# A change to a kernel

A Trainium2 kernel in Tile for eight cores. Each change is traced through the code before it is run; then its result is given, and at the end why.

## The inputs

From the reference program:

~~~python
kernel_name = 'mk_macaron_d1_jaxref_r2_a7ff87'
~~~

The reference program's inputs, by name, type and shape, before any split over the cores:

~~~text
L0_attn_x: bfloat16 [1, 4096, 1024]
L0_attn_W_in: bfloat16 [2048, 1024]
L0_attn_conv_w: bfloat16 [1024, 4]
L0_attn_conv_b: bfloat16 [1024]
L0_attn_W_xproj: bfloat16 [96, 1024]
L0_attn_W_dt: bfloat16 [1024, 64]
L0_attn_b_dt: bfloat16 [1024]
L0_attn_A_log: bfloat16 [1024, 16]
L0_attn_Dskip: bfloat16 [1024]
L0_attn_W_out: bfloat16 [1024, 1024]
L0_ffn_weight: bfloat16 [1024, 1024]
L0_ffn_bias: bfloat16 [1024]
~~~

## The kernel

This version passes the check below. Lines that stand in the diff are not repeated here, as marked.

~~~python
# ... lines 1 to 12 stand in the diff
ALU = mybir.AluOpType
AF = mybir.ActivationFunctionType
AX = mybir.AxisListType
P = 128
D = 1024
KB = D // P
NST = 16
NCH = 4
CT = 1024
GROUP = [list(range(8))]
LN_EPS = 1e-5
W_EPS = 1e-10
# ... lines 25 to 30 stand in the diff
        "L0_attn_W_dt": (ch, None),
        "L0_attn_b_dt": (ch,),
        "L0_attn_A_log": (ch, None),
        "L0_attn_Dskip": (ch,),
    }
def kernel(tc, ins, outs):
    nc = tc.nc
    ins = {k: v[tuple(slice(None) for _ in v.shape)] for k, v in ins.items()}
    outs = [o[tuple(slice(None) for _ in o.shape)] for o in outs]
    pid = nc.sync.partition_id()
# ... lines 41 to 84 stand in the diff
            if w == 1:
# ... lines 86 to 402 stand in the diff
~~~

## The check

Each version is built for the chip and then run in the instruction-level simulator with its race detector on. The run must end, and the outputs must be finite and agree with the reference within bounds. A version can fail by a data race, a semaphore race, a deadlock, NaN or inf, wrong values, a read of memory that it has not written, or a refusal by the build. The simulator fills memory that was never written with NaN and refuses most reads of bytes that still belong to an earlier tile. Tile gives a tile its slot at its first write; tiles of one tag take their slots in the order in which the code first writes them, while other ready work may be reordered; a deadlock over slots is found when the kernel is built.

## Change 1, to the kernel above

~~~diff
--- before.py
+++ after.py
@@ -1,12 +1,8 @@
+from contextlib import ExitStack
 import concourse.bass as bass
 import concourse.tile as tile
 from concourse import mybir
 from concourse.masks import make_identity
-from concourse.kernels.custom_comms.mesh import (
-    tile_mesh_allgather_device,
-    tile_mesh_reducescatter_device,
-    tile_mesh_alltoall_device,
-)
 F32 = mybir.dt.float32
 BF16 = mybir.dt.bfloat16
 F16 = mybir.dt.float16
@@ -25,6 +21,9 @@
 def input_shard_spec():
     ch = ("core_a", "core_b", "hbm")
     return {
+        "L0_attn_W_in": (None, ch),
+        "L0_attn_W_out": (None, ch),
+        "L0_ffn_weight": (None, ch),
         "L0_attn_conv_w": (ch, None),
         "L0_attn_conv_b": (ch,),
         "L0_attn_W_xproj": (None, ch),
@@ -41,44 +40,130 @@
     x_d = ins["L0_attn_x"].rearrange("a t d -> (a t) d")
     out_d = outs[0].rearrange("a t d -> (a t) d")
     bc_d = [nc.dram_tensor(f"bc_scratch{c}", [96, CT], F16) for c in range(NCH)]
-    from contextlib import ExitStack
     with ExitStack() as es:
         const = es.enter_context(tc.tile_pool(name="const", bufs=1))
         work = es.enter_context(tc.tile_pool(name="work", bufs=2))
         stage = es.enter_context(tc.tile_pool(name="stage", bufs=4))
         scanp = es.enter_context(tc.tile_pool(name="scanp", bufs=3))
-        bcp = es.enter_context(tc.tile_pool(name="bcp", bufs=4))
-        psw = es.enter_context(tc.tile_pool(name="psw", bufs=6, space=bass.MemoryType.PSUM))
+        bcp = es.enter_context(tc.tile_pool(name="bcp", bufs=2))
+        psw = es.enter_context(tc.tile_pool(name="psw", bufs=2, space=bass.MemoryType.PSUM))
         psy = es.enter_context(tc.tile_pool(name="psy", bufs=1, space=bass.MemoryType.PSUM))
-        flip = [0]
-        def evac(out, in_):
-            flip[0] ^= 1
-            if flip[0]:
-                nc.scalar.copy(out, in_)
-            else:
-                nc.vector.tensor_copy(out, in_)
-        xt = []
-        t0 = stage.tile([P, D], BF16, name="xt", bufs=4)
-        nc.sync.dma_start(t0[:], x_d[bass.ds(pid * P, P), :])
-        xt.append(t0)
-        wfs = [bcp.tile([P, 4, D], BF16, name=f"wf{i}", tag="bc") for i in range(2)]
-        w_d = ins["L0_ffn_weight"].rearrange("(b p) i -> p b i", p=P)
-        for b in range(0, KB, 2):
-            nc.sync.dma_start(wfs[b // 4][:, b % 4 : b % 4 + 2, :], w_d[:, b : b + 2, :])
+        es.enter_context(tc.manual_schedule())
+        def bank(tag, shape=(P, 512), dtp=F32):
+            return psw.tile(list(shape), dtp, name="ps_" + tag, tag=tag)
+        open_now = [0]
+        def collective(shared_outs, body, shared_ins=(), sems=1, stream=None, gap=1):
+            while open_now[0]:
+                yield
+            open_now[0] = 1
+            with tc.collective(
+                replica_groups=GROUP, shared_outs=shared_outs, shared_ins=list(shared_ins), sems=sems, stream=stream
+            ) as cc:
+                for _ in range(gap):
+                    yield
+                body(cc)
+            open_now[0] = 0
+            yield
+        def a2a(out, in_, out_sync=None):
+            def body(cc):
+                inc = cc.remote_dma_broadcast_einops(
+                    out, in_, remote_sem=cc.sems[0], rearrange="R P S F -> S P R F"
+                )
+                cc.wait_inc(cc.sems[0], inc, acquire=[out])
+            return collective([out], body)
+        def allgather(out, in_, stream=None):
+            def body(cc):
+                inc = cc.remote_dma_broadcast_einops(
+                    out, in_, remote_sem=cc.sems[0], repeat="R P F -> S P R F"
+                )
+                cc.wait_inc(cc.sems[0], inc, acquire=[out])
+            return collective([out], body, stream=stream)
+        def drain(*gens):
+            for g in gens:
+                for _ in g:
+                    pass
+        wfn = bcp.tile([P, KB, P], BF16, name="wfn", tag="cc")
+        nc.sync.dma_start(wfn[:], ins["L0_ffn_weight"].rearrange("(b p) i -> p b i", p=P))
+        xt = [stage.tile([P, D], BF16, name="xt") for _ in range(NCH)]
+        nc.sync.dma_start(xt[0][:], x_d[bass.ds(pid * P, P), :])
+        winn = bcp.tile([P, 2 * KB, P], BF16, name="winn", tag="bb")
+        w_in = ins["L0_attn_W_in"].rearrange("(b p) i -> p b i", p=P)
+        nc.sync.dma_start(winn[:, 0:KB, :], w_in[:, 0:KB, :])
+        nc.sync.dma_start(winn[:, KB:, :], w_in[:, KB:, :])
+        won = bcp.tile([P, KB, P], BF16, name="won", tag="cc")
+        nc.sync.dma_start(won[:], ins["L0_attn_W_out"].rearrange("(b p) i -> p b i", p=P))
         for c in range(1, NCH):
-            t = stage.tile([P, D], BF16, name="xt", bufs=4)
-            nc.sync.dma_start(t[:], x_d[bass.ds(pid * P + c * CT, P), :])
-            xt.append(t)
+            nc.sync.dma_start(xt[c][:], x_d[bass.ds(pid * P + c * CT, P), :])
         ident = const.tile([P, P], BF16, name="ident")
         make_identity(nc, ident[:])
-        ident16 = const.tile([P, P], F16, name="ident16")
-        nc.vector.tensor_copy(ident16[:], ident[:])
-        nident = const.tile([P, P], BF16, name="nident")
-        nc.vector.tensor_scalar_mul(nident[:], ident[:], -1.0)
         ones = const.tile([P, P], F32, name="ones")
         nc.vector.memset(ones[:], 1.0)
         mhalf = const.tile([P, 1], F32, name="mhalf")
         nc.vector.memset(mhalf[:], -0.5)
+        ident16 = const.tile([P, P], F16, name="ident16")
+        nc.vector.tensor_copy(ident16[:], ident[:])
+        acc = const.tile([P, 1], F32, name="acc")
+        nc.vector.tensor_reduce(acc[:], wfn[:], axis=AX.XY, op=ALU.add, apply_absolute_value=True)
+        accs = const.tile([P, 8, 1], F32, name="accs")
+        drain(allgather(accs[:], acc[:]))
+        def norm(halves, scale_ap, name, dtp, tag):
+            st = work.tile([P, 2, 6], F32, name="st")
+            for h in range(2):
+                nc.vector.bn_stats(st[:, h, :], halves[h])
+            mv = work.tile([P, 2], F32, name="mv")
+            nc.vector.bn_aggr(mv[:], st[:])
+            rs = work.tile([P, 1], F32, name="rs")
+            nc.vector.tensor_scalar(rs[:], mv[:, 1:2], LN_EPS, None, ALU.add)
+            nc.gpsimd.tensor_tensor(rs[:], rs[:], mhalf[:], ALU.pow)
+            yield
+            if scale_ap is not None:
+                nc.vector.tensor_scalar(rs[:], rs[:], scale_ap, None, ALU.mult)
+            xn = work.tile([P, D], dtp, name="xn", bufs=1)
+            for h in range(2):
+                nc.vector.tensor_scalar(
+                    xn[:, h * 512 : h * 512 + 512], halves[h], mv[:, 0:1], rs[:], ALU.subtract, ALU.mult
+                )
+            yield
+            pt = bank(tag, (P, KB, P), dtp)
+            idt = ident if dtp == BF16 else ident16
+            for j in range(KB):
+                nc.tensor.transpose(pt[:, j, :], xn[:, j * P : j * P + P], idt[:])
+            yield
+            xnT = work.tile([P, KB, P], dtp, name=name)
+            nc.scalar.copy(xnT[:], pt[:])
+            return xnT
+        wfT = const.tile([P, KB, D], BF16, name="wfT")
+        winu = const.tile([P, KB, D], BF16, name="winu")
+        winz = const.tile([P, KB, D], BF16, name="winz")
+        woutT = const.tile([P, KB, D], BF16, name="woutT")
+        def transpose_shard(src, tag):
+            pt = bank("pb", (P, KB, P), BF16)
+            for j in range(KB):
+                nc.tensor.transpose(pt[:, j, :], src[:, j, :], ident[:])
+            sh_t = work.tile([P, D], BF16, name="wsh", tag=tag, bufs=1)
+            nc.scalar.copy(sh_t[:], pt[:].rearrange("p b i -> p (b i)"))
+            return sh_t
+        accp = bank("pc")
+        nc.tensor.matmul(accp[:, :8], ones[:], accs[:, :, 0], start=True, stop=True)
+        tot = const.tile([P, 1], F32, name="tot")
+        nc.vector.tensor_reduce(tot[:], accp[:, :8], axis=AX.X, op=ALU.add)
+        th = const.tile([P, 1], F32, name="th")
+        nc.vector.tensor_scalar(th[:], tot[:], 1.0 / (D * D), W_EPS, ALU.mult, ALU.add)
+        nth = const.tile([P, 1], F32, name="nth")
+        nc.vector.tensor_scalar_mul(nth[:], th[:], -0.5)
+        nc.vector.tensor_scalar_mul(th[:], th[:], 0.5)
+        tern = work.tile([P, KB, P], BF16, name="tern", tag="xnT")
+        tl = work.tile([P, KB, P], BF16, name="tl", tag="x1nT")
+        nc.vector.tensor_scalar(tl[:], wfn[:], nth[:], None, ALU.is_lt)
+        for h in range(2):
+            sl = slice(h * 4, h * 4 + 4)
+            nc.vector.scalar_tensor_tensor(tern[:, sl, :], wfn[:, sl, :], th[:, 0:1], tl[:, sl, :], ALU.is_gt, ALU.subtract)
+        sh = const.tile([P, 1], F32, name="sh")
+        nc.vector.tensor_scalar_mul(sh[:], tot[:], 0.5 / (D * D))
+        wsh = transpose_shard(tern, "x2")
+        drain(allgather(wfT[:], wsh[:], stream="w"))
+        wsh = transpose_shard(winn[:, 0:KB, :], "o")
+        drain(allgather(winu[:], wsh[:], stream="w"))
         def load_col(name, key, w=1):
             raw = const.tile([P, w], BF16, name=name + "_r")
             src = ins[key]
@@ -86,317 +171,310 @@
                 src = src.unsqueeze(1)
             nc.scalar.dma_start(raw[:], src)
             f = const.tile([P, w], F32, name=name)
-            nc.vector.tensor_copy(f[:], raw[:])
-            return f
-        cw = load_col("cw", "L0_attn_conv_w", 4)
-        cb = load_col("cb", "L0_attn_conv_b")
-        bdt = load_col("bdt", "L0_attn_b_dt")
-        alog = load_col("alog", "L0_attn_A_log", NST)
-        dsk = load_col("dsk", "L0_attn_Dskip")
-        amat = const.tile([P, NST], F32, name="amat")
-        nc.scalar.activation(amat[:], alog[:], AF.Exp)
-        nc.vector.tensor_scalar_mul(amat[:], amat[:], -1.0)
-        cdiag = const.tile([P, 4, P], BF16, name="cdiag")
-        for k in range(4):
-            nc.vector.tensor_scalar_mul(cdiag[:, k, :], ident[:], cw[:, k : k + 1])
-        ddiag = const.tile([P, P], BF16, name="ddiag")
-        nc.vector.tensor_scalar_mul(ddiag[:], ident[:], dsk[:, 0:1])
+            return raw, f
+        biasr = const.tile([P, D], BF16, name="biasr")
+        nc.vector.memset(biasr[:], 0.0)
+        nc.scalar.dma_start(biasr[0:1, :], ins["L0_ffn_bias"].unsqueeze(0))
+        e0 = const.tile([P, P], BF16, name="e0")
+        nc.vector.memset(e0[:], 0.0)
+        nc.vector.memset(e0[0:1, :], 0.5)
+        cols = {}
+        for name, key, w in (
+            ("cw", "L0_attn_conv_w", 4), ("cb", "L0_attn_conv_b", 1), ("bdt", "L0_attn_b_dt", 1),
+            ("alog", "L0_attn_A_log", NST), ("dsk", "L0_attn_Dskip", 1),
+        ):
+            cols[name] = load_col(name, key, w)
         wxn = const.tile([96, P], BF16, name="wxn")
         nc.scalar.dma_start(wxn[:], ins["L0_attn_W_xproj"])
         wdn = const.tile([P, 64], BF16, name="wdn")
         nc.scalar.dma_start(wdn[:], ins["L0_attn_W_dt"])
-        biasr = const.tile([P, D], BF16, name="biasr")
-        nc.gpsimd.memset(biasr[:], 0.0)
-        nc.scalar.dma_start(biasr[0:1, :], ins["L0_ffn_bias"].unsqueeze(0))
-        e0 = const.tile([P, P], BF16, name="e0")
-        nc.vector.memset(e0[:], 0.0)
-        nc.vector.memset(e0[0:1, :], 0.5)
-        acc = const.tile([P, KB], F32, name="acc")
-        for b in range(KB):
-            if b % 2 == 0:
-                junk = work.tile([P, D], BF16, name="junk", tag="o", bufs=1)
-                nc.scalar.activation(junk[:], wfs[b // 4][:, b % 4, :], AF.Abs, accum_out=acc[:, b : b + 1])
-            else:
-                nc.vector.tensor_reduce(
-                    acc[:, b : b + 1], wfs[b // 4][:, b % 4, :], axis=AX.X, op=ALU.add, apply_absolute_value=True
-                )
-        accp = psw.tile([P, 512], F32, name="pw")
-        nc.tensor.matmul(accp[:, :KB], ones[:], acc[:], start=True, stop=True)
-        tot = const.tile([P, 1], F32, name="tot")
-        nc.vector.tensor_reduce(tot[:], accp[:, :KB], axis=AX.X, op=ALU.add)
-        sh = const.tile([P, 1], F32, name="sh")
-        nc.vector.tensor_scalar_mul(sh[:], tot[:], 0.5 / (D * D))
-        th = const.tile([P, 1], F32, name="th")
-        nc.vector.tensor_scalar(th[:], tot[:], 1.0 / (D * D), W_EPS, ALU.mult, ALU.add)
-        nc.vector.tensor_scalar_mul(th[:], th[:], 0.5)
-        nth = const.tile([P, 1], F32, name="nth")
-        nc.vector.tensor_scalar_mul(nth[:], th[:], -1.0)
-        wfT = const.tile([P, KB, D], BF16, name="wfT")
-        for b in range(KB):
-            g = work.tile([P, D], BF16, name="tg", tag="xnT")
-            nc.vector.tensor_scalar(g[:], wfs[b // 4][:, b % 4, :], th[:], None, ALU.is_gt)
-            l = work.tile([P, D], BF16, name="tl", tag="x1nT")
-            nc.vector.tensor_scalar(l[:], wfs[b // 4][:, b % 4, :], nth[:], None, ALU.is_lt)
-            for h in range(2):
-                pt = psw.tile([P, 4, P], F32, name="pw")
-                for j in range(4):
-                    ib = h * 4 + j
-                    nc.tensor.matmul(pt[:, j, :], g[:, ib * P : ib * P + P], ident[:], start=True, stop=False)
-                    nc.tensor.matmul(pt[:, j, :], l[:, ib * P : ib * P + P], nident[:], start=False, stop=True)
-                evac(wfT[:, h * 4 : h * 4 + 4, b * P : b * P + P], pt[:])
-        winT = const.tile([P, KB, 2 * D], BF16, name="winT")
-        woutT = const.tile([P, KB, D], BF16, name="woutT")
-        def load_wT(dst, src, b0, nb):
-            for bq in range(b0, b0 + nb, 4):
-                nat = bcp.tile([P, 4, D], BF16, name="nat", tag="bc")
-                nc.sync.dma_start(
-                    nat[:], src[bq * P : bq * P + 4 * P, :].rearrange("(b p) i -> p b i", p=P)
-                )
-                for i in range(4):
-                    b = bq + i
-                    pt = psw.tile([P, KB, P], BF16, name="pw")
-                    for j in range(KB):
-                        nc.tensor.transpose(pt[:, j, :], nat[:, i, j * P : j * P + P], ident[:])
-                    evac(dst[:, :, b * P : b * P + P], pt[:])
-        def small_w():
-            pt = psw.tile([P, P], BF16, name="pw")
+        wxT = const.tile([P, 96], BF16, name="wxT")
+        wdT = const.tile([96, P], BF16, name="wdT")
+        amat = const.tile([P, NST], F32, name="amat")
+        cdiag = const.tile([P, 4, P], BF16, name="cdiag")
+        ddiag = const.tile([P, P], BF16, name="ddiag")
+        cw, cb, bdt, alog, dsk = (cols[k][1] for k in ("cw", "cb", "bdt", "alog", "dsk"))
+        def small_consts():
+            for raw, f in cols.values():
+                nc.vector.tensor_copy(f[:], raw[:])
+            nc.scalar.activation(amat[:], alog[:], AF.Exp)
+            nc.vector.tensor_scalar_mul(amat[:], amat[:], -1.0)
+            for k in range(4):
+                nc.vector.tensor_scalar_mul(cdiag[:, k, :], ident[:], cw[:, k : k + 1])
+            nc.vector.tensor_scalar_mul(ddiag[:], ident[:], dsk[:, 0:1])
+            pt = bank("pb", (P, P), BF16)
             nc.tensor.transpose(pt[:, :96], wxn[:], ident[:96, :96])
-            wxT = const.tile([P, 96], BF16, name="wxT")
             nc.scalar.copy(wxT[:], pt[:, :96])
-            pt2 = psw.tile([P, P], BF16, name="pw")
+            pt2 = bank("pb", (P, P), BF16)
             nc.tensor.transpose(pt2[:64, :], wdn[:], ident[:])
-            wdT = const.tile([96, P], BF16, name="wdT")
             nc.vector.memset(wdT[:], 0.0)
             nc.scalar.copy(wdT[:64, :], pt2[:64, :])
-            return wxT, wdT
-        def norm(halves, scale_ap, name, dtp):
-            st = work.tile([P, 2, 6], F32, name="st")
-            for h in range(2):
-                nc.vector.bn_stats(st[:, h, :], halves[h])
-            mv = work.tile([P, 2], F32, name="mv")
-            nc.vector.bn_aggr(mv[:], st[:])
-            rs = work.tile([P, 1], F32, name="rs")
-            nc.vector.tensor_scalar(rs[:], mv[:, 1:2], LN_EPS, None, ALU.add)
-            nc.gpsimd.tensor_tensor(rs[:], rs[:], mhalf[:], ALU.pow)
-            if scale_ap is not None:
-                nc.vector.tensor_scalar(rs[:], rs[:], scale_ap, None, ALU.mult)
-            xn = work.tile([P, D], dtp, name="xn", bufs=1)
-            for h in range(2):
-                nc.vector.tensor_scalar(
-                    xn[:, h * 512 : h * 512 + 512], halves[h], mv[:, 0:1], rs[:], ALU.subtract, ALU.mult
-                )
-            pt = psw.tile([P, KB, P], dtp, name="pw")
-            idt = ident if dtp == BF16 else ident16
-            for j in range(KB):
-                nc.tensor.transpose(pt[:, j, :], xn[:, j * P : j * P + P], idt[:])
-            xnT = work.tile([P, KB, P], dtp, name=name)
-            nc.scalar.copy(xnT[:], pt[:])
-            return xnT
         def halves_of(t):
             return [t[:, 0:512], t[:, 512:1024]]
-        def ffn(src, xnT, dst, after=None):
-            pss = []
-            for h in range(2):
-                sl = slice(h * 512, h * 512 + 512)
-                ps = psw.tile([P, 512], F32, name="pw")
-                nc.tensor.matmul(ps[:], e0[:], biasr[:, sl], start=True, stop=False)
-                nc.tensor.matmul(ps[:], ident[:], src[:, sl], start=False, stop=False)
+        def ffn_half(src, xnT, h, tag):
+            sl = slice(h * 512, h * 512 + 512)
+            ps = bank(tag)
+            nc.tensor.matmul(ps[:], e0[:], biasr[:, sl], start=True, stop=False)
+            nc.tensor.matmul(ps[:], ident[:], src[:, sl], start=False, stop=False)
+            for k in range(KB):
+                nc.tensor.matmul(ps[:], xnT[:, k, :], wfT[:, k, sl], start=False, stop=(k == KB - 1))
+            return ps
+        x1nTs, ubufs, zTs, ucs, dts, dtus, yps = {}, {}, {}, {}, {}, {}, {}
+        def proj_half(w, x1nT, h, tag):
+            ps = bank(tag, (P, 4, P))
+            for j in range(4):
+                ob = h * 4 + j
                 for k in range(KB):
-                    nc.tensor.matmul(ps[:], xnT[:, k, :], wfT[:, k, sl], start=False, stop=(k == KB - 1))
-                nc.scalar.copy(dst[:, sl], ps[:])
-                pss.append(ps[:])
-                if after is not None:
-                    after(h)
-            return pss
-        x1s, x1nTs, ubufs, zTs, ucs, dts, dtus = {}, {}, {}, {}, {}, {}, {}
+                    nc.tensor.matmul(
+                        ps[:, j, :], w[:, k, ob * P : ob * P + P], x1nT[:, k, :], start=(k == 0), stop=(k == KB - 1)
+                    )
+            return ps
         def stage_a(c):
-            xnT = norm(halves_of(xt[c]), sh[:, 0:1], "xnT", BF16)
-            x1 = stage.tile([P, D], BF16, name="x1")
-            pss = ffn(xt[c], xnT, x1)
-            x1s[c] = x1
-            x1nT = norm(pss, None, "x1nT", F16)
+            x1 = xt[c]
+            xnT = yield from norm(halves_of(x1), sh[:, 0:1], "xnT", BF16, "pa")
+            yield
+            pss = [ffn_half(x1, xnT, 0, "pa")]
+            yield
+            pss.append(ffn_half(x1, xnT, 1, "pa"))
+            nc.scalar.copy(x1[:, 0:512], pss[0][:])
+            yield
+            nc.scalar.copy(x1[:, 512:1024], pss[1][:])
+            x1nT = yield from norm([p[:] for p in pss], None, "x1nT", F16, "pa")
             x1nTs[c] = x1nT
             yield
             uT = work.tile([P, KB, P], F16, name="uT", bufs=1)
-            for h in range(2):
-                ps = psw.tile([P, 4, P], F32, name="pw")
-                for j in range(4):
-                    ob = h * 4 + j
-                    for k in range(KB):
-                        nc.tensor.matmul(
-                            ps[:, j, :], winT[:, k, ob * P : ob * P + P], x1nT[:, k, :],
-                            start=(k == 0), stop=(k == KB - 1),
-                        )
-                nc.scalar.copy(uT[:, h * 4 : h * 4 + 4, :], ps[:])
-                yield
+            p0 = proj_half(winu, x1nT, 0, "pa")
+            yield
+            p1 = proj_half(winu, x1nT, 1, "pa")
+            nc.scalar.copy(uT[:, 0:4, :], p0[:])
+            yield
+            nc.scalar.copy(uT[:, 4:8, :], p1[:])
             ub = work.tile([P, 16 + CT], F16, name="ub")
             ubufs[c] = ub
-            tile_mesh_alltoall_device(
-                tc, ub[:, 16:].rearrange("p (r f) -> p r f", r=8), uT[:], replica_groups=GROUP
-            )
-            yield
-        def stage_b(c):
+            yield from a2a(ub[:, 16:].rearrange("p (r f) -> p r f", r=8), uT[:])
+        zps = {}
+        def stage_z(c, fin=True):
+            zps[c] = [proj_half(winz, x1nTs[c], 0, "pc")]
+            yield
+            zps[c].append(proj_half(winz, x1nTs[c], 1, "pc"))
+            yield
+            if fin:
+                silu_z(c)
+                yield
+        def silu_z(c):
+            zT = stage.tile([P, KB, P], F16, name="zT", bufs=3)
+            zTs[c] = zT
+            for h in range(2):
+                nc.scalar.activation(zT[:, h * 4 : h * 4 + 4, :], zps[c][h][:], AF.Silu)
+        def stage_b(c, with_z=True):
             ub = ubufs[c]
             if c == 0:
-                nc.gpsimd.memset(ub[:, 0:16], 0.0)
+                nc.vector.memset(ub[:, 0:16], 0.0)
             else:
                 nc.vector.tensor_copy(ub[:, 0:16], ubufs[c - 1][:, CT : CT + 16])
-            uc = work.tile([P, CT], F16, name="uc")
-            ucs[c] = uc
-            for h in range(2):
-                ps = psw.tile([P, 512], F32, name="pw")
+            pcv = []
+            for h in range(2):
+                ps = bank("pb")
                 for k in range(4):
                     o = 13 + k + h * 512
                     nc.tensor.matmul(ps[:], cdiag[:, k, :], ub[:, o : o + 512], start=(k == 0), stop=(k == 3))
-                nc.scalar.activation(uc[:, h * 512 : h * 512 + 512], ps[:], AF.Silu, bias=cb[:, 0:1])
-            pr = work.tile([96, CT], F16, name="pr", bufs=1)
-            for h in range(2):
-                ps = psw.tile([P, 512], F32, name="pw")
+                pcv.append(ps)
+            if with_z:
+                yield from stage_z(c, False)
+            else:
+                yield
+            uc = work.tile([P, CT], F16, name="uc")
+            ucs[c] = uc
+            for h in range(2):
+                nc.scalar.activation(uc[:, h * 512 : h * 512 + 512], pcv[h][:], AF.Silu, bias=cb[:, 0:1])
+            if with_z:
+                silu_z(c)
+            yield
+            pxs = []
+            for h in range(2):
+                ps = bank("pb")
                 nc.tensor.matmul(ps[:96, :], wxT[:], uc[:, h * 512 : h * 512 + 512], start=True, stop=True)
-                nc.scalar.copy(pr[:, h * 512 : h * 512 + 512], ps[:96, :])
+                pxs.append(ps)
+            yield
+            pr = work.tile([96, CT], F16, name="pr", tag="prx", bufs=1)
+            for h in range(2):
+                nc.scalar.copy(pr[:, h * 512 : h * 512 + 512], pxs[h][:96, :])
             shd = work.tile([12, CT], F16, name="shd", bufs=1)
-            tile_mesh_reducescatter_device(tc, shd[:], pr[:], "R (S p) f -> S p f", replica_groups=GROUP)
-            xd = work.tile([96, CT], F16, name="xd", bufs=1)
+            def rs_body(cc):
+                inc = cc.remote_dma_broadcast_einops(
+                    shd[:], pr[:], remote_sem=cc.sems[0], reduce="R (S p) f -> S p f", op=ALU.add
+                )
+                cc.wait_inc(cc.sems[0], inc, acquire=[shd[:]], acquire_for_writing=[pr[:]])
+            yield from collective([shd[:]], rs_body, shared_ins=[pr[:]])
+            xd = work.tile([96, CT], F16, name="xd", tag="prx", bufs=1)
             bcd = bc_d[c][:, :]
-            with tc.collective(replica_groups=GROUP, shared_outs=[xd[:], bcd], sems=2) as cc:
+            def ag_body(cc):
                 s0, s1 = cc.sems
                 i0 = cc.remote_dma_broadcast_einops(xd[:], shd[:], remote_sem=s0, repeat="R p f -> S (R p) f")
                 i1 = cc.remote_dma_broadcast_einops(bcd, shd[:], remote_sem=s1, repeat="R p f -> S (R p) f")
                 cc.wait_inc(s0, i0, acquire=[xd[:]])
                 cc.wait_inc(s1, i1, acquire=[bcd])
-            yield
-            x1nT = x1nTs[c]
-            zT = stage.tile([P, KB, P], F16, name="zT", bufs=3)
-            zTs[c] = zT
-            for h in range(2):
-                ps = psw.tile([P, 4, P], F32, name="pw")
-                for j in range(4):
-                    ob = KB + h * 4 + j
-                    for k in range(KB):
-                        nc.tensor.matmul(
-                            ps[:, j, :], winT[:, k, ob * P : ob * P + P], x1nT[:, k, :],
-                            start=(k == 0), stop=(k == KB - 1),
-                        )
-                nc.scalar.activation(zT[:, h * 4 : h * 4 + 4, :], ps[:], AF.Silu)
-                yield
+            yield from collective([xd[:], bcd], ag_body, sems=2)
+            yield
             dt = work.tile([P, CT], F32, name="dt")
             dts[c] = dt
-            for h in range(2):
-                sl = slice(h * 512, h * 512 + 512)
-                ps = psw.tile([P, 512], F32, name="pw")
-                nc.tensor.matmul(ps[:], wdT[:], xd[:, sl], start=True, stop=True)
-                nc.scalar.activation(dt[:, sl], ps[:], AF.Softplus, bias=bdt[:, 0:1])
+            pds = []
+            for h in range(2):
+                ps = bank("pb")
+                nc.tensor.matmul(ps[:], wdT[:], xd[:, h * 512 : h * 512 + 512], start=True, stop=True)
+                pds.append(ps)
+            yield
+            for h in range(2):
+                nc.scalar.activation(dt[:, h * 512 : h * 512 + 512], pds[h][:], AF.Softplus, bias=bdt[:, 0:1])
+            yield
             dtu = work.tile([P, CT], BF16, name="dtu")
             nc.vector.tensor_tensor(dtu[:], uc[:], dt[:], ALU.mult)
             dtus[c] = dtu
             yield
-        hstate = {}
-        yps = {}
-        def stage_s(c):
-            dt, dtu, uc = dts[c], dtus[c], ucs[c]
-            py = psy.tile([P, CT], F32, name="py")
-            yps[c] = py
-            hs = work.tile([P, NST], F32, name="hs")
-            hstate[c] = hs
-            for h in range(2):
-                nc.tensor.matmul(py[:, h * 512 : h * 512 + 512], ddiag[:], uc[:, h * 512 : h * 512 + 512], start=True, stop=False)
-            bbs, ccs, das, bs = {}, {}, {}, {}
-            def pre(n):
-                if n >= NST:
-                    return
-                if n % 4 == 0:
-                    bb = bcp.tile([P, 4, CT], F16, name="bb", tag="bc")
-                    nc.sync.dma_start(bb[:], bc_d[c][64 + n : 68 + n, :].partition_broadcast(P))
-                    cc = bcp.tile([P, 4, CT], F16, name="cc", tag="bc")
-                    nc.sync.dma_start(cc[:], bc_d[c][80 + n : 84 + n, :].partition_broadcast(P))
-                    bbs[n // 4], ccs[n // 4] = bb, cc
-                da = scanp.tile([P, CT], F32, name="da")
-                nc.scalar.activation(da[:], dt[:], AF.Exp, scale=amat[:, n : n + 1])
-                das[n] = da
-                b = scanp.tile([P, CT], BF16, name="b", bufs=4)
-                eng = nc.gpsimd if n % 8 in (2, 4, 7) else nc.vector
-                eng.tensor_tensor(b[:], dtu[:], bbs[n // 4][:, n % 4, :], ALU.mult)
-                bs[n] = b
-            pre(0)
-            pre(1)
-            for n in range(NST):
-                pre(n + 2)
-                hh = scanp.tile([P, CT], BF16, name="hh")
-                init = 0.0 if c == 0 else hstate[c - 1][:, n : n + 1]
-                nc.vector.tensor_tensor_scan(hh[:], das[n][:], bs[n][:], init, ALU.mult, ALU.add)
-                if c < NCH - 1:
-                    nc.gpsimd.tensor_copy(hs[:, n : n + 1], hh[:, CT - 1 : CT])
-                hc = scanp.tile([P, CT], BF16, name="hc")
-                nc.gpsimd.tensor_tensor(hc[:], hh[:], ccs[n // 4][:, n % 4, :], ALU.mult)
-                for h in range(2):
-                    sl = slice(h * 512, h * 512 + 512)
-                    nc.tensor.matmul(py[:, sl], ident[:], hc[:, sl], start=False, stop=(n == NST - 1))
-                yield
         def stage_c(c):
             py = yps[c]
             yT = work.tile([P, CT], BF16, name="yT", tag="yT", bufs=1)
             for h in range(2):
                 nc.scalar.copy(yT[:, h * 512 : h * 512 + 512], py[:, h * 512 : h * 512 + 512])
             yr = work.tile([P, 8, P], BF16, name="yr", tag="yr", bufs=1)
-            tile_mesh_alltoall_device(
-                tc, yr[:], yT[:].rearrange("p (s f) -> p s f", s=8), replica_groups=GROUP
-            )
-            yield
-            yg = work.tile([P, 8, P], BF16, name="yg", tag="yg", bufs=1)
+            yield from a2a(yr[:], yT[:].rearrange("p (s f) -> p s f", s=8))
+            yg = yr
             nc.vector.tensor_tensor(yg[:], yr[:], zTs[c][:], ALU.mult)
+            yield
             x2 = work.tile([P, D], BF16, name="x2", tag="x2", bufs=1)
+            pss = []
             for h in range(2):
                 sl = slice(h * 512, h * 512 + 512)
-                ps = psw.tile([P, 512], F32, name="pw")
-                nc.tensor.matmul(ps[:], ident[:], x1s[c][:, sl], start=True, stop=False)
+                ps = bank("pc")
+                nc.tensor.matmul(ps[:], ident[:], xt[c][:, sl], start=True, stop=False)
                 for k in range(KB):
                     nc.tensor.matmul(ps[:], yg[:, k, :], woutT[:, k, sl], start=False, stop=(k == KB - 1))
-                nc.scalar.copy(x2[:, sl], ps[:])
-            yield
-            xnT = norm(halves_of(x2), sh[:, 0:1], "xnT", BF16)
+                pss.append(ps)
+                if h == 1:
+                    nc.scalar.copy(x2[:, 0:512], pss[0][:])
+                yield
+            nc.scalar.copy(x2[:, 512:1024], pss[1][:])
+            xnT = yield from norm(halves_of(x2), sh[:, 0:1], "xnT", BF16, "pc")
             yield
             o = work.tile([P, D], BF16, name="o", tag="o", bufs=1)
-            def send(h):
+            p0 = ffn_half(x2, xnT, 0, "pc")
+            yield
+            p1 = ffn_half(x2, xnT, 1, "pc")
+            nc.scalar.copy(o[:, 0:512], p0[:])
+            yield
+            nc.scalar.copy(o[:, 512:1024], p1[:])
+            for h in range(2):
                 sl = slice(h * 512, h * 512 + 512)
-                og = bcp.tile([P, 8, 512], BF16, name="og", tag="bc")
-                tile_mesh_allgather_device(tc, og[:], o[:, sl], "R P F -> S P R F", replica_groups=GROUP)
+                og = work.tile([P, 8, 512], BF16, name="og", bufs=1)
+                yield from allgather(og[:], o[:, sl])
                 nc.sync.dma_start(
                     out_d[c * CT : c * CT + CT, sl].rearrange("(r p) f -> p r f", p=P), og[:]
                 )
-            ffn(x2, xnT, o, send)
-            yield
-        def drain(*gens):
+        bbs, ccs, das, bs, hcs, hstate = {}, {}, {}, {}, {}, {}
+        NG = NCH * NST
+        def load_bb(q):
+            if q >= NG // 4:
+                return
+            c, n = q // 4, q % 4 * 4
+            bb = bcp.tile([P, 4, CT], F16, name="bb", tag="bb")
+            nc.sync.dma_start(bb[:], bc_d[c][64 + n : 68 + n, :].partition_broadcast(P))
+            bbs[q] = bb
+        def load_cc(q):
+            if q >= NG // 4:
+                return
+            c, n = q // 4, q % 4 * 4
+            cc = bcp.tile([P, 4, CT], F16, name="cc", tag="cc")
+            nc.sync.dma_start(cc[:], bc_d[c][80 + n : 84 + n, :].partition_broadcast(P))
+            ccs[q] = cc
+        def pre(g):
+            if g >= NG:
+                return
+            c, n = g // NST, g % NST
+            da = scanp.tile([P, CT], F32, name="da", bufs=4)
+            nc.scalar.activation(da[:], dts[c][:], AF.Exp, scale=amat[:, n : n + 1])
+            das[g] = da
+            b = scanp.tile([P, CT], BF16, name="b", bufs=4)
+            eng = nc.gpsimd if n % 8 in (2, 4, 7) else nc.vector
+            eng.tensor_tensor(b[:], dtus[c][:], bbs[g // 4][:, n % 4, :], ALU.mult)
+            bs[g] = b
+        def scan(g):
+            c, n = g // NST, g % NST
+            if n == 0:
+                hstate[c] = work.tile([P, NST], F32, name="hs")
+            hh = scanp.tile([P, CT], BF16, name="hh")
+            init = 0.0 if c == 0 else hstate[c - 1][:, n : n + 1]
+            nc.vector.tensor_tensor_scan(hh[:], das.pop(g)[:], bs.pop(g)[:], init, ALU.mult, ALU.add)
+            hc = scanp.tile([P, CT], BF16, name="hc", bufs=4)
+            nc.gpsimd.tensor_tensor(hc[:], hh[:], ccs[g // 4][:, n % 4, :], ALU.mult)
+            if c < NCH - 1:
+                nc.gpsimd.tensor_copy(hstate[c][:, n : n + 1], hh[:, CT - 1 : CT])
+            hcs[g] = hc
+        def ysum(g):
+            c, n = g // NST, g % NST
+            if n == 0:
+                py = psy.tile([P, CT], F32, name="py")
+                yps[c] = py
+                for h in range(2):
+                    sl = slice(h * 512, h * 512 + 512)
+                    nc.tensor.matmul(py[:, sl], ddiag[:], ucs[c][:, sl], start=True, stop=False)
+            hc = hcs.pop(g)
+            for h in range(2):
+                sl = slice(h * 512, h * 512 + 512)
+                nc.tensor.matmul(yps[c][:, sl], ident[:], hc[:, sl], start=False, stop=(n == NST - 1))
+        def seq(*gens):
             for g in gens:
-                for _ in g:
-                    pass
-        def interleave(main, sides):
-            sides = list(sides)
-            i = 0
-            for _ in main:
-                while sides:
-                    g = sides[i % len(sides)]
-                    if next(g, StopIteration) is StopIteration:
-                        sides.remove(g)
-                        continue
-                    i += 1
-                    break
-            drain(*sides)
-        ga = {c: stage_a(c) for c in range(NCH)}
-        gb = {c: stage_b(c) for c in range(NCH)}
-        gc = {c: stage_c(c) for c in range(NCH)}
-        load_wT(winT, ins["L0_attn_W_in"], 0, KB)
-        wxT, wdT = small_w()
-        drain(ga[0])
-        load_wT(winT, ins["L0_attn_W_in"], KB, KB)
-        drain(gb[0])
-        load_wT(woutT, ins["L0_attn_W_out"], 0, KB)
-        drain(ga[1])
-        for c in range(NCH):
-            if c + 1 < NCH:
-                drain(gb[c + 1])
-            if c >= 1:
-                drain(gc[c - 1])
-            if c + 2 < NCH:
-                drain(ga[c + 2])
-            drain(stage_s(c))
-        drain(gc[NCH - 1])
+                yield from g
+        def step(gens):
+            for g in list(gens):
+                if next(g, StopIteration) is StopIteration:
+                    gens.remove(g)
+        small_consts()
+        drain(stage_a(0))
+        b0 = stage_b(0, with_z=False)
+        a1 = stage_a(1)
+        for _ in range(4):
+            next(b0)
+        live = [b0, a1]
+        rest = []
+        def weights_late():
+            w1 = transpose_shard(winn[:, KB:, :], "yT")
+            w2 = transpose_shard(won, "yr")
+            yield
+            yield from allgather(winz[:], w1[:], stream="w")
+            yield from allgather(woutT[:], w2[:], stream="w")
+        while b0 in live:
+            step(live)
+        load_bb(0)
+        load_cc(0)
+        pre(0)
+        pre(1)
+        sides = live
+        wl = weights_late()
+        for g in range(NG + 2):
+            c, n = g // NST, g % NST
+            if n % 4 == 2 and g < NG:
+                load_bb(g // 4 + 1)
+                load_cc(g // 4 + 1)
+            pre(g + 2)
+            if g < NG:
+                scan(g)
+            if g >= 2:
+                ysum(g - 2)
+            if c == 0:
+                if n == 0:
+                    sides = [seq(a1, stage_a(2)), wl]
+                if n == 5:
+                    sides.insert(0, seq(stage_z(0), stage_b(1)))
+                if n < 6:
+                    step(sides)
+            elif c < NCH and n == 0:
+                if c + 1 < NCH:
+                    sides.insert(0, stage_b(c + 1))
+                if c + 2 < NCH:
+                    sides.append(stage_a(c + 2))
+            if n == 1 and c >= 1:
+                sides.append(stage_c(c - 1))
+            step(sides)
+            if c < NCH and n == 13:
+                drain(*[s for s in sides[:1]]) if c + 1 < NCH else None
+        drain(*sides)
~~~

### Trace

1. Hunks in order.
- Imports: the three mesh helpers go and `ExitStack` moves to the top.
- `input_shard_spec`: `W_in`, `W_out` and `ffn_weight` become column shards, [2048,128], [1024,128] and [1024,128].
- Pools: `bcp` gets 2 buffers with tags `bb`/`cc`; `psw` gets 2 per tag over `pa`, `pb`, `pc`; `tc.manual_schedule()` is entered.
- Hand-written collectives run under an `open_now` flag. Weight shards are transposed locally and gathered into `wfT`, `winu`, `winz`, `woutT`.
- `load_col` returns pairs, and constants are built in `small_consts`.
- `stage_a`, `stage_b` and `stage_c` become finer generators, `xt` doubles as x1, and the scan becomes `load_bb`, `load_cc`, `pre`, `scan`, `ysum`, driven by one loop over `NG + 2`.

2. PSUM. Three tags of 2 tiles make 6 banks, and `py` is [P,1024] F32, 4 KiB, 2 banks. The sum is 8, the full count. `(P, KB, P)` at 2 bytes is 2 KiB, one bank. Fits.

3. SBUF in bytes per partition.
- const: the four weights 65536, plus `biasr` 2048, `cdiag` 1024 and small tiles, about 71616.
- work: `xn` 2048, `xnT` 4096, `x1nT` 4096, `x2`/`o`/`yT`/`yr` 8192, `uT` 2048, `ub` 4160, `uc` 4096, `prx` 2048, `shd` 2048, `dt` 8192, `dtu` 4096, `og` 8192, small 384: 53696.
- stage: 8192 + 6144 = 14336.
- scanp: 16384 + 8192 + 6144 + 8192 = 38912.
- bcp: 4 x 8192 = 32768.
The total is 211328. The Trainium skill's SBUF page gives about 208 KiB usable, 212992. It fits with about 1,500 bytes left, provided no helper takes more.

4. Weight layout. `src[:, j, :]` is [out row p, local input i]; its transpose lands at `pt[i, j, p]`, so `wsh[i, out]` = W[out, local i]. `"R P F -> S P R F"` puts rank R in `wfT[:, R, :]`, which is block k of the contraction against `xnT[:, k, :]`. Rank order follows the same `ch` tuple as the channel shards. Agrees.

5. Ternary values. `acc` sums |W| over the shard, `accs` gathers 8 columns, the ones matmul sums partitions, and `tot` sums the 8. `nth` takes -0.5 of `th` before `th` itself is halved, so they are opposite. `tern` is (w > th) - (w < nth). `sh` is unchanged. The numbers hold.

6. In-place `x1 = xt[c]`. Both `ffn_half` calls read `src` before `nc.scalar.copy(x1[:, 0:512], ...)` in code order, and `stage_c` reads `xt[c]` only for the residual. Tracked dependencies order this.

7. Prologue. After four `next(b0)`, the reduce-scatter of b0 is open in its gap. Eight joint steps finish b0 and leave a1 after its second `xn`. Then `load_bb(0)` reads `bc_d[0]`, which `wait_inc(s1, ..., acquire=[bcd])` covers.

8. Does `stage_z(0)` read `winz` too early? At n=0 two steps run: `wl` transposes, then opens. At n=1 its body issues the `winz` gather, and at n=2 the `woutT` gather. At n=5 `stage_z(0)` starts. The writer precedes the reader.

9. Tags `bb`/`cc`. Slots start as `winn`, bb0 and `wfn`, `won`. cc0 takes `wfn`'s slot, whose reads are over. At n=2 bb1 takes `winn` and cc1 takes `won`, both last read by the transposes at n=0. A middle trip at g=4q+2: `pre` already passed 4q-1 and `scan` passed 4q-1, so chunk q-1 is dead. At g=14, q=4 needs `bc_d[1]`; stage_b(1) was drained at n=13. Closed by that drain.

10. Can `drain` spin on `open_now`? At c=0, n=13, `stage_b(1)` itself holds the flag and a2 waits, so draining sides[0] releases it. At c=1, b2 ends at n=12; a3 opens at n=12 and its body clears the flag at n=13; C0 then opens, but sides[0] is a3, which only returns. At c=2, sides[0] is C1, past its first gather body, with the flag 0. At the end C2 stops at g=64, and C3 alone remains at g=65. No spin.

11. Rotating tiles.
- `ub2` takes ub0 after stage_b(1) copied its tail at n=7. `ub3` takes ub1 after stage_b(2) read it.
- `x1nT2` follows both `stage_z(0)` matmuls; `x1nT3` follows `stage_z(1)`.
- `dt2` at c=1, n=9 follows the last `pre` of chunk 0. `zT3` at c=2 follows `yg` of chunk 0.
- `py`: `ysum(15)` runs at g=17, C0 copies `py` in that trip, and `ysum(16)` writes at g=18.
- `hc` with 4 buffers against a lag of 2 is enough.
All have their last read in the code before the slot's new write.

12. `pc` between `stage_z` and `stage_c`. stage_b(2) uses it at n=0 to n=2; C0 asks first at n=4. Separate.

13. `xn`, `bufs=1`, shared by two live norms. a3 starts at c=1, n=0: its second norm gives statistics at n=6, `xn` at n=7, transposes at n=8. C0 starts at n=1: gap, body n=2, `yg` n=3, products n=4 and 5, statistics n=6, `xn` at n=7. So C0 writes a second `xn` in code before the transposes that read a3's. Is that a cycle? VectorE would stop at C0's `xn` until TensorE has done a3's eight transposes. Ahead of those on TensorE stands `ysum(22)`, fed by `scan(22)`, earlier on VectorE. The bank for a3's `pt` needs reads of `pss[0]`, also earlier on VectorE and ScalarE. Nothing TensorE needs lies behind the stalled write. With per-engine order it is a wait. Only a builder that places instructions in one total order would find a slot deadlock; the printed lines do not show that.

14. `prx`: `pr` gives its slot to `xd`, a remote destination. `acquire_for_writing=[pr[:]]` precedes the next collective, which offers `xd`. That line closes it as far as shown. How the helper counts is not printed.

15. Operand rules. GpSimd touches `rs`, `hh`, `cc`, `bb`, `dtu`, all SBUF. Each accumulation opens with `start=True` in a bank of its own group; `proj_half` finishes one column group before the next opens, as the PSUM page needs within one bank. The [P,1] operands are F32.

16. Weighing. Values, spaces and order close. The riskiest access is the second `xn` at c=1, n=7; it closes through `nc.tensor.transpose(pt[:, j, :], xn[...]...)`, which depends on no later VectorE work. If that fails, a build-time deadlock would come first. The forecast is a pass with real doubt on that slot.

Verdict before the run: it passes the check (chance of passing: 60 in 100).

### Result

The version passed the check.

## Why change 1 passed

A near version produced NaN or inf:

~~~text
concourse.bass_interp.WorkerFailure: Worker process crashed during simulation: 4 (exit code 1), 5 (exit code 1), 6 (exit code 1), 7 (exit code 1), 8 (exit code 1)
Worker 4 raised bass_rust.NonfiniteError: bc_scratch1 has 524288 nan elements, 100%
(The other workers' errors are in this exception's `raised`, and on stderr.)
~~~

From that version to this one:

~~~diff
--- before.py
+++ after.py
@@ -455,5 +455,4 @@
             if n % 4 == 2 and g < NG:
                 load_bb(g // 4 + 1)
-            if n % 4 == 0 and g < NG:
                 load_cc(g // 4 + 1)
             pre(g + 2)
~~~

The fragile place is the prefetch that crosses a chunk boundary. `load_cc(4)` reads `bc_d[1]`, which only the all-gather inside `stage_b(1)` fills.

By hand count, `stage_b(1)` runs its first part at n=7, opens its reduce-scatter at n=11, issues it at n=12 and opens its all-gather at n=13. The body is then emitted by `drain(*[s for s in sides[:1]])` in that same trip. The passing version calls `load_cc(g // 4 + 1)` under `n % 4 == 2`, so chunk 4 is requested at g=14, after the writer stands in the code. `cc.wait_inc(s1, i1, acquire=[bcd])` makes this core's later reads of `bcd` wait for the count.

The near version called it under `n % 4 == 0`, hence at g=12, before any writer was emitted. No earlier write existed for the read to wait on, and it met unwritten DRAM. The message fits: `bc_scratch1` is chunk 1, and 524288 = 128 x 4 x 1024 is one broadcast `cc` tile, 100% NaN. The `bb` load stayed under `n % 4 == 2`, so chunk 4 of `bb` is requested at g=14, behind the writer; the `cc` load at g=12 is the only read of `bc_d[1]` ahead of it. The deciding rule, writer before reader in program order, follows from the code; the message confirms it.

On a chip. No chip run of this version is shown, and a pass in the simulator leaves that open.

The trace in hindsight. Step 9 decided it: "At g=14, q=4 needs `bc_d[1]`; stage_b(1) was drained at n=13". That is the ordering the near version breaks, though step 16 ranked the second `xn` as riskier. Recounts agree: eight joint steps in step 7, the SBUF total 211328 with about 1,500 bytes left, and the flag trips of step 10. The result settles the doubts of steps 3 and 13 for the build and simulator: the space fits and the early `xn` write is no slot deadlock. Step 13 left the builder's placement order open, and step 14 left the helper's counting open; neither guessed.

To carry over. When a prefetch in a hand-ordered generator loop reads a DRAM scratch that a collective fills, count the trip in which the collective's body is emitted and check that the first prefetch crossing into the next chunk comes later in the code.
